# A change to a kernel

A Trainium2 kernel in raw Bass. Each change is traced through the code before it is run; then its result is given, and at the end why.

## The inputs

From the reference program:

~~~python
kernel_name = 'mk_seq_preln_d1_jaxref_r4_4ca510'
~~~

The reference program's inputs, by name, type and shape:

~~~text
L0_attn_hidden_states: float32 [2, 2048, 256]
L0_attn_w_qkv: float32 [768, 256]
L0_attn_b_qkv: float32 [768]
L0_ffn_ln1_w: float32 [256]
L0_ffn_ln1_b: float32 [256]
L0_ffn_ln2_w: float32 [256]
L0_ffn_ln2_b: float32 [256]
L0_ffn_conv_w: float32 [256, 1, 3]
L0_ffn_attn_w: float32 [256, 768]
L0_ffn_proj_w: float32 [256, 256]
L0_ffn_router_w: float32 [256, 4]
L0_ffn_expert_wv: float32 [4, 256, 2048]
L0_ffn_expert_proj: float32 [4, 1024, 256]
~~~

## The kernel

This version passes the check below. Parts that the changes do not touch are left out, as marked.

~~~python
import concourse.bass as bass
from concourse import mybir
from contextlib import ExitStack
FP32 = mybir.dt.float32
BF16 = mybir.dt.bfloat16
FP32R = mybir.dt.float32r
ALU = mybir.AluOpType
ACT = mybir.ActivationFunctionType
AX = mybir.AxisListType
B = 2
T = 2048
C = 256
P = 128
NT = T // P
CH = C // P
H = 16
D = C // H
HG = 4
NG = H // HG
QC = 512
NC = T // QC
TC = QC // P
VW = D + 1
# ... lines 24 to 27 left out
F = 4 * C
NE = B * NT + E4 - 1
# ... lines 30 to 34 left out
N = B * NT
class Phase:
    def __init__(self, nc, ctx, tag):
        self.nc, self.ctx, self.tag = nc, ctx, tag
    def sb(self, name, shape, dt):
        return self.ctx.enter_context(self.nc.sbuf_tensor(name + self.tag, shape, dt))
    def right(self, name, shape, dt):
        return self.ctx.enter_context(self.nc.sbuf_tensor(name + self.tag, shape, dt, side="right"))
    def sem(self, name):
        return self.ctx.enter_context(self.nc.semaphore(name + self.tag))
class Norm:
# ... lines 46 to 60 left out
    def add_rows(self, dve, X, n):
        return dve.bn_stats(self.st[:, n, :], X[:, n, :])
    def sum_up(self, dve, b, last):
# ... lines 64 to 71 left out
        dve.tensor_scalar(self.ve[:, 1, t], self.mv[:, t, 1], 1.0 + EPS, EPS * EPS, ALU.mult, ALU.add).then_inc(self.var_ready, 1)
# ... lines 73 to 90 left out
def local_phase(nc, PS, V, X, norm, later, src, w_dram, bias_c, bias_v, even_odd, identf, x_out):
    ctx = ExitStack()
    with ctx:
        ph = Phase(nc, ctx, "A")
        sb, sem = ph.sb, ph.sem
        G = N // TC
        R = 4
        NB = QC // HD
        W = sb("W", [P, CH, 3 * C], FP32)
        IDF = norm.IDF
# ... lines 101 to 115 left out
        mx = sb("mx", [P, R * NB], FP32)
        sm = sb("sm", [P, R * NB, HD], FP32)
        pr = sb("pr", [P, 2, R, 2, 2 * CH, P // HD, HD], FP32)
        yT = sb("yT", [P, HG, D, P], FP32)
        rd = sb("rd", [P, 2, TC, HG], FP32)
        yo = sb("yo", [P, 4, HG, TC, D], FP32)
        pT = PS[:, 0, 0:C].rearrange("p (c t) -> p c t", c=CH)
        pQ = PS[:, 1, :]
        pV = PS[:, 2, 0:C]
        pO = PS[:, 3, :]
        pY = [PS[:, i, :] for i in (2, 0)]
        pS = PS[:, 4:8, :]
        S3 = pS.rearrange("p r (n k) -> p (r n) k", k=HD)
        consts = sem("consts")
# ... lines 130 to 152 left out
        NU = HG * D // TC
        WEIGH = {(k, i): [TC * (k - 1) + i] for k in range(1, G + 1) for i in range(TC)}
        WEIGH.update({(NC + 1, i): [] for i in (0, 1)})
        WEIGH.update({(NC + 1, 2 + u): [TC * NC + 2 * u, TC * NC + 2 * u + 1] for u in (0, 1)})
        TURNS = {(NC + 1, 0): range(0, NU // 2), (NC + 1, 1): range(NU // 2, NU), (G, TC - 1): range(NU, 2 * NU)}
        block = ctx.enter_context(nc.Block())
        @block.sync
        def _(sp):
            for k in range(G):
                b, c = divmod(k, NC)
                sp.dma_start(X[:, TC * k:TC * (k + 1), :], src(b)[:, TC * c:TC * (c + 1), :]).then_inc(rows[k], 16)
            for dst, s in later:
                sp.dma_start(dst, s).then_inc(norm.loaded, 16)
            for k in range(G):
                b, c = divmod(k, NC)
                sp.wait_ge(x_ready, D // TC * (k + 1))
                sp.dma_start(x_out(b)[:, TC * c:TC * (c + 1), :], X[:, TC * k:TC * (k + 1), :]).then_inc(norm.x_stored, 16)
        @block.gpsimd
        def _(pool):
            pool.memset(V[:, :, :, D:VW], 1.0).then_inc(ones, 1)
            pool.memset(ZB[:, :], 0.0).then_inc(ones, 1)
            pool.memset(pr[:, :, :, :, :, :, :], 0.0).then_inc(ones, 1)
            for u in range(B * NU):
                g, q = divmod(u, D // TC)
                x = X[:, HG * g:HG * (g + 1), TC * D * q:TC * D * (q + 1)].rearrange("p j (s d) -> p j s d", d=D)
# ... lines 178 to 180 left out
        def _(act):
            act.dma_start(IDF[:, :], identf).then_inc(consts, 16)
            act.dma_start(W[:, :, :], w_dram).then_inc(consts, 16)
            act.dma_start(BC[:, :, :], bias_c).then_inc(consts, 16)
            act.dma_start(BV[:, :], bias_v).then_inc(consts, 16)
            act.dma_start(EO[:, :], even_odd).then_inc(consts, 16)
# ... lines 187 to 190 left out
            def rows_out(n):
                k, i = divmod(n, TC)
# ... lines 193 to 197 left out
            def heads_out(k, u):
                a, f = divmod(u, CH)
# ... lines 200 to 212 left out
            def values_out(n):
# ... lines 214 to 217 left out
                act.activation(yT[:, :, :, P // D * i:P // D * (i + 1)].rearrange("p g s a -> p g a s"),
                               pO.rearrange("p (g a s) -> p g a s", g=HG, s=D), ACT.Copy).then_inc(yt_ready, 1)
            act.wait_ge(consts, N_CONST)
# ... lines 221 to 236 left out
            norm.root(act, 0)
        @block.vector
        def _(dve):
# ... lines 240 to 244 left out
            def variances(k):
                dve.wait_ge(rows[k], 16)
                t = slice(TC * k, TC * (k + 1))
                for n in range(TC * k, TC * (k + 1)):
                    last = dve.bn_stats(st[:, n, :], X[:, n, :])
# ... lines 250 to 254 left out
            def inverses(k):
# ... lines 256 to 258 left out
            def normalise(n):
                if n >= 4:
                    dve.wait_ge(tp_done, n - 3)
                dve.tensor_scalar(hn[:, n % 4, :], X[:, n, :], mv[:, n, 0:1], rs[:, n:n + 1],
                                  ALU.subtract, ALU.mult).then_inc(hn_ready, 1)
            def values(n):
                dve.wait_ge(v_done, n + 1)
                dve.tensor_tensor(V[:, n, :, 0:D], pV.rearrange("p (h d) -> p h d", h=H),
                                  BV[:, :].rearrange("p (h d) -> p h d", h=H), ALU.add).then_inc(v_ready, 1)
            def subtract(k):
# ... lines 269 to 271 left out
                link(dve.reduce_max(mx[:, :], S3, AX.X))
                dve.tensor_tensor(sm[:, :, :], S3, mx[:, :].unsqueeze(2).broadcast_to([P, R * NB, HD]), ALU.subtract)\
# ... lines 274 to 285 left out
            def results(u):
                dve.wait_ge(y_done, u + 1)
                o = pY[u % 2].rearrange("p (s j w) -> p s j w", s=TC, j=HG)
# ... lines 289 to 291 left out
                dve.tensor_tensor(yo[:, u % 4, :, :, :].rearrange("p j s d -> p s j d"), o[:, :, :, 0:D],
                                  rd[:, u % 2, :, :].unsqueeze(3).broadcast_to([P, TC, HG, D]), ALU.mult).then_inc(y_ready, 1)
            dve.wait_ge(consts, N_CONST)
            dve.tensor_scalar(BQ[:, :], BC[:, 0, :], D ** -0.5, None, ALU.mult).then_inc(bias_ready, 1)
            dve.tensor_tensor(BK[:, :, :], BC[:, 1, :].unsqueeze(2).broadcast_to([P, CH, 2]),
                              EO[:, :].unsqueeze(1).broadcast_to([P, CH, 2]), ALU.mult).then_inc(bias_ready, 1)
            dve.wait_ge(ones, 3)
            variances(0)
            inverses(0)
# ... lines 301 to 303 left out
            for k in range(-2, G + 1):
                for i in range(TC):
                    n = TC * (k + 2) + i + 2
                    if n < N:
                        if n % TC == 0:
                            inverses(n // TC)
# ... lines 310 to 318 left out
                    if k == G and i == 0:
                        dve.wait_ge(x_ready, NU)
                        for m in range(NT):
                            last = norm.add_rows(dve, X, m)
                        norm.sum_up(dve, 0, last)
# ... lines 324 to 328 left out
        def _(pe):
# ... lines 330 to 339 left out
            def heads(k, u):
                a, f = divmod(u, CH)
# ... lines 342 to 349 left out
            def values(n):
                k, i = divmod(n, TC)
# ... lines 352 to 358 left out
            def scores(k):
# ... lines 360 to 373 left out
            def weigh(n):
                k, i = divmod(n, TC)
# ... lines 376 to 381 left out
                for f in range(CH):
                    for r in range(R):
                        for e in range(2):
                            h = 2 * R * f + 2 * r + e
                            g, j = divmod(h, HG)
                            last = pe.matmul(pO[HD * j:HD * j + VW, g * P:(g + 1) * P], V[:, n, h, :],
                                             pr[:, i // 2, r, i % 2, 2 * f + e, :, :].rearrange("p j q -> p (j q)"), start=True, stop=True)
                last.then_inc(pv_done, 1)
            def turn_back(u, v_begun, t_begun):
                b, v = divmod(u, NU)
                g, q = divmod(v, D // TC)
# ... lines 393 to 399 left out
                for s in range(TC):
                    last = pe.transpose(pY[u % 2][:, s * P:(s + 1) * P], yT[:, g, TC * q + s, :], IDF[:, :])
                last.then_inc(y_done, 1)
            pe.wait_ge(consts, N_CONST)
            pe.wait_ge(ones, 3)
            pe.matmul(pO, ZB[:, 0:P], ZB[:, :], start=True, stop=True)
            for k in range(-2, G + 1):
                if 0 <= k < G:
                    scores(k)
# ... lines 409 to 418 left out
def project_phase(nc, PS, V, X, norm, con, pt, stacks):
    ctx = ExitStack()
    with ctx:
        ph = Phase(nc, ctx, "PB")
        sb, sem = ph.sb, ph.sem
        W, RC, RS, LW, LB, CW = con.W, con.RC, con.RS, con.LW, con.LB, con.CW
        IDF, mv, rs = norm.IDF, norm.mv, norm.rs
        hT = sb("hT", [P, CH, B, T + 2], FP32)
# ... lines 427 to 433 left out
        pT = [PS[:, i, 0:CH * P].rearrange("p (c t) -> p c t", c=CH) for i in (0, 1)]
        pQ = [PS[:, i, :] for i in (2, 3)]
        pV = [PS[:, i, 0:C] for i in (4, 5)]
        pP = [PS[:, i, :].rearrange("p (n t) -> p n t", n=4) for i in (6, 7)]
# ... lines 438 to 458 left out
        def _(sp):
            for k in range(N // TC):
                b, c = divmod(k, NC)
                sp.wait_ge(pbd_ready, TC * (k + 1))
                sp.wait_ge(pba_ready, TC * (k + 1))
                sp.dma_start(pt[b].rearrange("n p t -> p n t")[:, :, c * QC:(c + 1) * QC], PB[:, k % 2, :, :].bitcast(FP32))\
                  .then_inc(pt_stored[k % 2], 16)
                if 0 < k <= NC:
                    sp.wait_ge(pt_stored[(k - 1) % 2], 16 * ((k - 1) // 2 + 1))
                    for dst, rows in stacks(k - 1):
                        sp.dma_start(dst, rows).then_inc(norm.stk_loaded[0], 16)
            for i in range(2):
                sp.wait_ge(pt_stored[i], 16 * (N // TC // 2))
            sp.wait_ge(norm.x_stored, 16 * B * NC)
        @block.gpsimd
        def _(pool):
# ... lines 475 to 484 left out
        def _(act):
            def normalise(n):
# ... lines 487 to 490 left out
                act.activation(hn[:, n % 4, :], X[:, n, :], ACT.Identity, scale=rs[:, 1, n:n + 1], bias=shift[:, n:n + 1]).then_inc(hn_ready, 1)
            def evacuate(n):
                b, i = divmod(n, NT)
# ... lines 494 to 499 left out
            def values(n):
                act.wait_ge(qkv_done, n + 1)
                act.activation(V[:, n, :, 0:D], pV[n % 2].rearrange("p (h d) -> p h d", h=H), ACT.Copy).then_inc(v_ready, 1)
            def parts_out(n):
                k, i = divmod(n, TC)
# ... lines 505 to 508 left out
            act.wait_ge(norm.loaded, con.N_CONST)
# ... lines 510 to 512 left out
            for s in range(N + LP + 1):
# ... lines 514 to 521 left out
                if s == ROOTS:
                    norm.root(act, 1)
        @block.vector
        def _(dve):
# ... lines 526 to 530 left out
            def shifts(b):
                t = slice(NT * b, NT * (b + 1))
                link(norm.invert(dve, b))
                dve.scalar_tensor_tensor(out=shift[:, t], in0=mv[:, t, 0], scalar=-1.0, in1=rs[:, 1, t], op0=ALU.mult, op1=ALU.mult)\
                   .then_inc(shift_ready, 1)
            def convolve(k):
                b, q = divmod(k, NC)
# ... lines 538 to 540 left out
                for tap in range(3):
                    for c in range(CH):
                        dst = hc[:, k % 2, c, :]
                        past = hT[:, c, b, q * QC + tap:(q + 1) * QC + tap]
                        if tap == 0:
                            last = dve.tensor_scalar(dst, past, CW[:, c, 0:1], None, ALU.mult)
                        else:
                            last = dve.scalar_tensor_tensor(out=dst, in0=past, scalar=CW[:, c, tap:tap + 1], in1=dst,
                                                            op0=ALU.mult, op1=ALU.add)
# ... lines 550 to 552 left out
            def rotate(n):
# ... lines 554 to 562 left out
                for lo in (0, half):
                    hi = half - lo
                    dve.tensor_tensor(rb4[:, :, :, lo:lo + half], s4[:, :, :, hi:hi + half],
                                      RS[:, i, :, lo:lo + half].unsqueeze(2).broadcast_to([P, 2, H, half]), ALU.mult)
                dve.tensor_tensor(ra4, s4, RC[:, i, :, :].unsqueeze(2).broadcast_to([P, 2, H, D]), ALU.mult)\
                   .then_inc(ro_ready, 1)
            def parts_out(n):
                k, i = divmod(n, TC)
# ... lines 571 to 576 left out
            dve.wait_ge(norm.loaded, con.N_CONST)
            dve.wait_ge(zeroed, 1)
            shifts(0)
            for s in range(-AHEAD, N + LP):
                if 0 <= s < SUMS:
                    for m in (2 * s, 2 * s + 1):
                        last = norm.add_rows(dve, X, NT + m)
                if s == SUMS - 1:
                    norm.sum_up(dve, 1, last)
                if s == INVERSES:
                    shifts(1)
                    link(dve.tensor_tensor(norm.nb[:, :], mv[:, :, 0], rs[:, 0, :], ALU.mult))
                    link(dve.tensor_scalar(norm.nb[:, :], norm.nb[:, :], -1.0, None, ALU.mult))
# ... lines 590 to 596 left out
        def _(pe):
# ... lines 598 to 604 left out
            def project(n):
                k, i = divmod(n, TC)
# ... lines 607 to 624 left out
            pe.wait_ge(norm.loaded, con.N_CONST)
# ... lines 626 to 633 left out
def stack_loads(pt, stk, g, c):
    b, hg = divmod(g, NG)
    half, r0 = divmod(hg * HG * D, P)
    t = slice(c * QC, (c + 1) * QC)
    loads = []
    for n in range(len(PARTS_Q)):
        for a in range(2):
            part = (PARTS_Q, PARTS_K)[a][n]
            rows = pt[b, 4 * part + 2 * a + half, r0:r0 + HG * D, t].rearrange("(j x d) t -> x d j t", x=2, d=D)
            for x in range(2):
                r = R_BASE[x] + n * D
                loads.append((stk[:, :, :, :].bitcast(FP32)[r:r + D, a, :, t], rows[x]))
    return loads
class Results:
    def __init__(self, nc, ctx, V, dram, inverses):
        ph = Phase(nc, ctx, "Y")
        self.N = B * NG * NC
        self.CHUNKS = [2, 0, 3, 1]
        self.dram = dram
        self.inverses = inverses
# ... lines 654 to 656 left out
        self.YT = [V[:, NT * b:NT * (b + 1), :, :].rearrange("p n h w -> p (n h w)")[:, 0:CH * T].rearrange("p (c t) -> p c t", c=CH)
                   for b in range(B)]
# ... lines 659 to 665 left out
        self.loaded = [[ph.sem(f"loaded{b}{c}") for c in range(NC)] for b in range(B)]
    def collect(self, sp, n):
        sp.wait_ge(self.ready, n + 1)
        sp.wait_ge(self.den_free, max(1, n))
        for j in range(HG):
# ... lines 671 to 674 left out
    def put_inverses(self, sp, n):
        sp.wait_ge(self.inverted, n + 1)
        sp.dma_start(self.inverses[n % 2].rearrange("j (p t) -> (j p) t", p=HD), self.SUM[:, n % 2, :]).then_inc(self.inverses_put, 16)
    def spread(self, sp, n):
        sp.wait_ge(self.inverses_put, 16 * (n + 1))
        for j in range(HG):
            sp.dma_start(self.DEN[HD * j:HD * j + D, n % 2, :],
                         self.inverses[n % 2, j:j + 1, :].broadcast_to([D, QC])).then_inc(self.den_put[n % 2], 16)
    def scale(self, pool, n):
        pool.wait_ge(self.den_put[n % 2], 64 * (n // 2 + 1))
        pool.tensor_tensor(self.OT[:, n % 2, :], self.OT[:, n % 2, :], self.DEN[:, n % 2, :], ALU.mult).then_inc(self.den_free, 1)
    def store(self, sp, n):
        g, q = divmod(n, NC)
        b, hg = divmod(g, NG)
        c = self.CHUNKS[q]
        half, r0 = divmod(hg * HG * D, P)
        sp.wait_ge(self.den_free, n + 2)
        for j in range(HG):
            sp.dma_start(self.dram[b, half, r0 + D * j:r0 + D * (j + 1), c * QC:(c + 1) * QC],
                         self.OT[HD * j:HD * j + D, n % 2, :]).then_inc(self.stored[n % 2], 16)
    def wait_stored(self, sp, n):
        for i in range(2):
            sp.wait_ge(self.stored[i], 64 * ((n - i + 1) // 2))
# ... lines 698 to 704 stand in the diff
        sb, sem = ph.sb, ph.sem
        GG = B * NG
        E = HG
        LEAD = 21
        PVLAG = 2
        STACKS = 16
        NPAR = 2
        PAST = 9
        CHUNKS = [2, 0, 3, 1]
# ... lines 714 to 721 left out
        STEPS = [(c, kt, max(0, kt - TC * c) * P) for c in CHUNKS
                 for kt in spread(range(TC * c), range(TC * c, TC * (c + 1)), of_steps)]
        PAIRS = [(c, i, k, p) for c in CHUNKS
                 for i, k in spread([(i, k) for i in range(TC) for k in range(c)], [(i, c) for i in reversed(range(TC))], of_pairs)
                 for p in range(HG // 2)]
        NS = len(STEPS)
        assert len(PAIRS) == 2 * NS
        BEGIN = [min(s for s in range(NS) if STEPS[s][0] == c) for c in CHUNKS]
        LAST = [max(s for s in range(NS) if STEPS[s][0] == c) for c in CHUNKS]
        TAKEN = [max(n for n in range(2 * NS) if PAIRS[n][0] == c) // 2 - LEAD for c in CHUNKS]
        MROW = {t + 2: q for q, t in enumerate(TAKEN)}
        RESULT = {s + PVLAG + 2: q for q, s in enumerate(LAST)}
# ... lines 734 to 747 stand in the diff
        def masked(kind, g, m):
            return kind == "scores" and PAIRS[m][0] == PAIRS[m][2]
# ... lines 750 to 776 stand in the diff
        consts = sem("consts")
        masks = sem("masks")
        zeroed = sem("zeroed")
        on_ready = sem("on_ready")
        ones_put = sem("ones_put")
        stk_loaded = norm.stk_loaded
# ... lines 783 to 789 stand in the diff
        pv_done = sem("pv_done")
        early_done = sem("early_done")
        N_LOAD = 2 * 2 * len(PARTS_Q) * NC
        block = ctx.enter_context(nc.Block())
        @block.sync
        def _(sp):
            def background(s):
                g, r = divmod(s, NS)
                if r < STACKS and g + 1 < GG:
                    if r == 0 and g + 1 >= NPAR:
                        sp.wait_ge(s_done, E * NS * (g + 2 - NPAR))
                    sp.wait_ge(s_done, max(1, E * s))
                    loads = [load for c in range(NC) for load in stack_loads(pt, stk[(g + 1) % NPAR], g + 1, c)]
                    for dst, rows in loads[r * N_LOAD // STACKS:(r + 1) * N_LOAD // STACKS]:
                        sp.dma_start(dst, rows).then_inc(stk_loaded[(g + 1) % NPAR], 16)
                elif later:
                    sp.wait_ge(s_done, E * s)
                    dst, rows = later.pop(0)
                    sp.dma_start(dst, rows).then_inc(early_done, 16)
                elif constants:
                    sp.wait_ge(s_done, E * s)
                    dst, rows = constants.pop(0)
# ... lines 812 to 821 stand in the diff
                    sp.wait_ge(m_loaded, 64 * n)
# ... lines 823 to 835 stand in the diff
            later = list(early)
            n_early = len(later)
# ... lines 838 to 846 stand in the diff
                for g, q in results_of(s - 5):
                    res.put_inverses(sp, NC * g + q)
                for g, q in results_of(s - 6):
                    res.spread(sp, NC * g + q)
                for g, q in results_of(s - PAST):
                    res.store(sp, NC * g + q)
                if 0 <= s < NS * GG:
                    background(s)
            res.store(sp, res.N - 2)
            sp.wait_ge(early_done, 16 * n_early)
# ... lines 857 to 863 stand in the diff
                for x in range(2):
                    r = R_BASE[x] + R_MAX
                    pool.dma_start(stk32[g][r:r + 1, 1, :, :].rearrange("o p (n q) -> o (p n) q", q=QC),
                                   ON.unsqueeze(1).broadcast_to([1, HG // 2 * NC, QC])).then_inc(ones_put, 16)
            pool.wait_ge(ones_put, 16 * 2 * NPAR)
            for n in range(res.N - 1):
                res.scale(pool, n)
        @block.scalar
        def _(act):
            act.wait_ge(zeroed, 1)
            act.wait_ge(masks, 3)
            for s in range(NS * GG + PVLAG + 2):
                for e in range(E):
                    if s < NS * GG:
                        off = STEPS[s % NS][2]
# ... lines 879 to 883 left out
                    if e == 0:
                        g, r = divmod(s - PVLAG - 1, NS)
                        if r in LAST and g >= 0:
                            n = NC * g + LAST.index(r)
                            act.wait_ge(pv_done, NS * g + r + 1)
                            if n >= 2:
                                act.wait_ge(res.stored[n % 2], 64 * (n // 2))
                            act.activation(OT[:, n % 2, :], pO, ACT.Copy).then_inc(res.ready, 1)
        @block.vector
        def _(dve):
            def take_scores(g, m, n):
                c, i, k, p = PAIRS[m]
                q = NC * g + CHUNKS.index(c)
                dve.wait_ge(m_put, n + 1)
# ... lines 898 to 917 stand in the diff
            for kind, g, m in order:
# ... lines 919 to 930 stand in the diff
                res.invert(dve, n)
        @block.tensor
# ... lines 933 to 946 stand in the diff
                w = width(c, i, k)
                out = pM[n % 2]
                for x in range(2):
                    r = rows_of(x, R_MAX)
                    last = pe.matmul(out[:, x, 0:w], stk[g % NPAR][r, 0, p, qt * P:(qt + 1) * P],
                                     stk[g % NPAR][r, 1, p, k * QC:k * QC + w], start=True, stop=k != c)
                if k == c:
                    pe.wait_ge(masks, 3)
                    for x in range(2):
                        r = rows_of(x, P // 2)
                        pe.matmul(out[:, x, w - P:w], HV[r, 0, :], MQ[r, 0, :], start=False, stop=False)
                    for x in range(2):
# ... lines 959 to 976 stand in the diff
                if heads[0] == 0 and r in BEGIN:
                    pe.wait_ge(m_loaded, 64 * (NC * g + CHUNKS.index(c) + 1))
                diagonal = kt >= TC * c
                for e in heads:
                    n = E * s + e
                    if n >= 3:
                        pe.wait_ge(e_done, n - 2)
                    rows = rows_of(e % 2, R_MAX + 1)
                    last = pe.matmul(pS[n % 3][:, off:QC], stk[g % NPAR][rows, 1, e // 2, kt * P:(kt + 1) * P],
# ... lines 986 to 995 left out
            def weigh(s, half):
                g, r = divmod(s, NS)
                b, hg = divmod(g, NG)
                c, kt, off = STEPS[r]
                if half == 0:
                    pe.wait_ge(e_done, E * (s + 1))
                    if r in BEGIN:
                        pe.wait_ge(res.ready, NC * g + CHUNKS.index(c))
# ... lines 1004 to 1009 left out
                for j in range(HG):
                    last = pe.matmul(pO[HD * j:HD * j + VW, cols], V[:, NT * b + kt, HG * hg + j, :],
# ... lines 1012 to 1014 left out
            for s in range(FIRST, END):
# ... lines 1016 to 1019 left out
                items = beside(s)
                now = 0 <= s < NS * GG
                late = 0 <= s - PVLAG < NS * GG
                begins = late and (s - PVLAG) % NS in BEGIN
                for t in items[:1]:
                    item(*t)
                if now:
                    score(s, (0, 1))
                if late and not begins:
                    weigh(s - PVLAG, 0)
                for t in items[1:2]:
                    item(*t)
                if now:
# ... lines 1033 to 1040 stand in the diff
    ctx = ExitStack()
    with ctx:
        ph = Phase(nc, ctx, "C")
        sb, sem = ph.sb, ph.sem
        LG = mem.LG
        NR = 4
        LAG, BACK = 2, 9
        NV = 16
        PW, RW = mem.PW, mem.RW
        YY = sb("YY", [P, NV, C], FP32)
# ... lines 1051 to 1060 left out
        pP = [PS[:, i, 0:C] for i in range(NP_)]
        pH = [PS[:, i, 0:C].rearrange("p (c t) -> p c t", c=CH) for i in (4, 5)]
        pL = PS[:, 6, 0:N * E4]
# ... lines 1064 to 1080 left out
        def _(sp):
            def rows_in(k):
                t = slice(TC * k, TC * (k + 1))
                sp.dma_start(RES[:, t, :], x1d[:, t, :]).then_inc(x1_loaded[k], 16)
            rows_in(0)
            res.collect(sp, res.N - 1)
            rows_in(1)
            rows_in(2)
            res.put_inverses(sp, res.N - 1)
            res.wait_stored(sp, res.N - 1)
            for f in range(CH):
                res.load(sp, 1, f, 0)
            res.spread(sp, res.N - 1)
            rows_in(3)
            res.store(sp, res.N - 1)
            res.wait_stored(sp, res.N)
            for c in range(1, NC):
                for f in range(CH):
                    res.load(sp, 1, f, c)
                rows_in(NC + c - 1)
# ... lines 1101 to 1108 left out
        def _(pool):
            res.scale(pool, res.N - 1)
# ... lines 1111 to 1115 left out
        def _(act):
            act.wait_ge(mem.loaded, 16 * mem.n_loads)
            for n in range(N + BACK):
                k, i = divmod(n - BACK + 2, TC)
# ... lines 1120 to 1123 left out
                if n < N:
# ... lines 1125 to 1128 left out
                    act.activation(YY[:, n % NV, :], RES[:, n, :], ACT.Identity, scale=norm.rs[:, 0, n:n + 1],
                                   bias=norm.nb[:, n:n + 1]).then_inc(y0_ready, 1)
                m = n - BACK
                if m >= 0:
# ... lines 1133 to 1135 left out
                    for c in range(CH):
                        last = act.activation(hT[:, m % NR, c, :], pH[m % 2][:, c, :], ACT.Identity,
                                              scale=mem.LNW[:, c:c + 1], bias=mem.LNB[:, c:c + 1])
                    last.then_inc(hT_ready, 1)
        @block.vector
        def _(dve):
# ... lines 1142 to 1146 left out
            for s in range(N + TC + 1):
                if s == 3:
                    res.invert(dve, res.N - 1)
# ... lines 1150 to 1168 left out
                if 0 <= m < N:
                    dve.tensor_scalar(H2[:, m, :], YY[:, m % NV, :], mv[:, m, 0:1], rs[:, m:m + 1], ALU.subtract, ALU.mult)\
# ... lines 1171 to 1175 left out
        def _(pe):
            def project(n):
                b, i = divmod(n, NT)
                pe.wait_ge(res.loaded[b][i // TC], 16 * CH)
                if n >= NP_:
                    pe.wait_ge(y1_ready, n - NP_ + 1)
                for c in range(CH):
                    last = pe.matmul(pP[n % NP_], res.YT[b][:, c, i * P:(i + 1) * P], PW[:, c, :], start=(c == 0), stop=(c == CH - 1))
                last.then_inc(p_done, 1)
            def transposes_back(m):
# ... lines 1186 to 1188 left out
                for c in range(CH):
                    last = pe.transpose(pH[m % 2][:, c, :], H2[:, m, c * P:(c + 1) * P], mem.IDF[:, :])
# ... lines 1191 to 1196 left out
            pe.wait_ge(mem.loaded, 16 * mem.n_loads)
# ... lines 1198 to 1204 left out
def expert_phase(nc, PS, mem, wp, rows, out):
    ctx = ExitStack()
    with ctx:
        ph = Phase(nc, ctx, "D")
        sb, sem = ph.sb, ph.sem
        LG, WL = mem.LG, mem.WV
# ... lines 1211 to 1226 left out
        base = sb("base", [P, E4], FP32)
# ... lines 1228 to 1230 left out
        place = sb("place", [P, N], FP32)
# ... lines 1232 to 1251 left out
        pG = PS[:, 0:4, :].rearrange("p a b -> p (a b)")
        pU = PS[:, 4:6, :].rearrange("p a (b t) -> p (a b) t", t=P)
        pX = PS[:, 6, 0:C].rearrange("p (c t) -> p c t", c=CH)
        pD = PS[:, 7, 0:C]
        pA = PS[:, 0, 0:E4 * N]
        pB = PS[:, 1, 0:E4 * N]
        pI = PS[:, 2, 0:3 * NE]
# ... lines 1259 to 1263 left out
        pW = [PS[:, i, :] for i in (4, 5, 7)]
# ... lines 1265 to 1290 left out
        o_stored = mem.o_stored
# ... lines 1292 to 1295 left out
        def _(sp):
# ... lines 1297 to 1301 left out
        def _(pool):
# ... lines 1303 to 1311 left out
            for j in range(NE):
                pool.wait_ge(yo_ready, j + 1)
                pool.indirect_dma_start(out, bass.IndirectOffsetOnAxis(ap=dst[:, j:j + 1], axis=0),
                                        yo[:, j % 2, :], None, bounds_check=B * T - 1, oob_is_err=False)\
# ... lines 1316 to 1321 left out
        def _(act):
# ... lines 1323 to 1355 left out
        def _(dve):
# ... lines 1357 to 1361 left out
            dve.tensor_scalar(INEG[:, :], mem.IDF[:, :], -1.0, None, ALU.mult).then_inc(neg_ready, 1)
            dve.wait_ge(mem.loaded, 16 * mem.n_loads)
            link(dve.reduce_max(mxl[:, :], LG[:, :, :], AX.X))
            link(dve.tensor_tensor(ge[:, :, :], LG[:, :, :], mxl[:, :].unsqueeze(2).broadcast_to([P, N, E4]), ALU.is_ge))
            link(dve.tensor_tensor(ge[:, :, :], ge[:, :, :], mem.RANK[:, :].unsqueeze(1).broadcast_to([P, N, E4]), ALU.mult))
            link(dve.reduce_max(mxl[:, :], ge[:, :, :], AX.X))
# ... lines 1368 to 1370 left out
            link(dve.tensor_tensor_scan(inc2, mem.RESET[:, :], tot2, 0.0, ALU.mult, ALU.add))
# ... lines 1372 to 1375 left out
            link(dve.tensor_tensor_scan(ts[:, :], mem.ONE[:, 0:E4], nf[:, :], 0.0, ALU.mult, ALU.add))
            link(dve.tensor_tensor(ts[:, :], ts[:, :], nf[:, :], ALU.subtract))
            link(dve.tensor_scalar(base[:, :], ts[:, :], float(P), None, ALU.mult))
            link(dve.tensor_tensor(inc2, inc2, tot2, ALU.subtract))
            link(dve.tensor_tensor(inc2, inc2, pA, ALU.add))
            link(dve.tensor_tensor(inc_[:, :, :], inc_[:, :, :], base[:, :].unsqueeze(2).broadcast_to([P, E4, N]), ALU.add))
            link(dve.tensor_tensor(inc2, inc2, oh2, ALU.mult))
            link(dve.reduce_sum(slotf[:, :], inc_[:, :, :].rearrange("p e n -> p n e"), AX.X))
# ... lines 1384 to 1386 left out
            link(dve.scalar_tensor_tensor(out=place[:, :], in0=tilef[:, :], scalar=-float(P), in1=slotf[:, :], op0=ALU.mult, op1=ALU.add))
            link(dve.tensor_tensor(TL1[:, :, 0, :], mem.IOTA[:, 0:NE].unsqueeze(1).broadcast_to([P, N, NE]),
                                   tilef[:, :].unsqueeze(2).broadcast_to([P, N, NE]), ALU.is_equal))
            dve.tensor_scalar(TL1[:, :, 1, :], TL1[:, :, 0, :], mem.ROW[:, 0:1], None, ALU.mult).then_inc(one_hot, 1)
            dve.tensor_tensor(TL1[:, :, 2, :], TL1[:, :, 0, :], mem.IOTA[:, 0:N].unsqueeze(2).broadcast_to([P, N, NE]), ALU.mult)\
               .then_inc(one_hot, 1)
            for k in range(TC):
                t = slice(N // TC * k, N // TC * (k + 1))
                dve.tensor_tensor(PL1[:, t, :], mem.IOTA[:, :].unsqueeze(1).broadcast_to([P, N // TC, P]),
                                  place[:, t].unsqueeze(2).broadcast_to([P, N // TC, P]), ALU.is_equal).then_inc(one_hot, 1)
            link(dve.tensor_tensor(cmp_[:, :, :], mem.TILE[:, :].unsqueeze(2).broadcast_to([1, NE, E4 - 1]),
                                   ts[0:1, 1:E4].unsqueeze(1).broadcast_to([1, NE, E4 - 1]), ALU.is_ge))
            link(dve.reduce_sum(eidf[:, :], cmp_[:, :, :], AX.X))
# ... lines 1400 to 1402 left out
            link(dve.scalar_tensor_tensor(out=tokf[:, :], in0=inv[:, 2, :], scalar=float(P), in1=inv[:, 1, :], op0=ALU.mult, op1=ALU.add))
            dve.tensor_copy(src[:, :], tokf[:, :]).then_inc(src_ready, 1)
            link(dve.scalar_tensor_tensor(out=dstf[:, :], in0=inv[:, 0, :], scalar=-float(B * T), in1=tokf[:, :], op0=ALU.mult, op1=ALU.add))
            link(dve.tensor_scalar(dstf[:, :], dstf[:, :], float(B * T), None, ALU.add))
# ... lines 1407 to 1410 left out
            def xT_out(j):
# ... lines 1412 to 1415 left out
                for c in range(CH):
                    last = dve.tensor_scalar(xT[:, c, :], pX[:, c, :], mem.LNW[:, c:c + 1], mem.LNB[:, c:c + 1], ALU.mult, ALU.add)
# ... lines 1418 to 1434 left out
            for j in range(NE):
# ... lines 1436 to 1439 left out
                dve.tensor_tensor(u[:, :], sg[:, :], pG[:, F:2 * F], ALU.mult).then_inc(u_ready, 1)
# ... lines 1441 to 1447 left out
        def _(pe):
            pe.wait_ge(mem.loaded, 16 * mem.n_loads)
            pe.wait_ge(oh_ready, 1)
            pe.matmul(pA, mem.LOWER[:, :], oh2, start=True, stop=True)
            pe.matmul(pB, mem.ONE[:, :], oh2, start=True, stop=True).then_inc(cnt_done, 1)
            def low_part(i):
                pe.wait_ge(high_ready, HIGHS.index(i) + 1)
                for k in range(Q):
# ... lines 1456 to 1458 left out
                    pe.matmul(pW[m % 3], mem.IDF[:, :], part(WL32, i)[:, k * QC:(k + 1) * QC], start=True, stop=False)
# ... lines 1460 to 1469 left out
            def rows_in(j):
# ... lines 1471 to 1473 left out
                for c in range(CH):
                    last = pe.transpose(pX[:, c, :], xs[:, j % NX, c * P:(c + 1) * P], mem.IDF[:, :])
# ... lines 1476 to 1504 left out
            def hidden(j):
# ... lines 1506 to 1508 left out
                for f in range(F // P):
                    last = pe.transpose(pU[:, f, :], u[:, f * P:(f + 1) * P], mem.IDF[:, :])
# ... lines 1511 to 1534 left out
class Memory:
    def __init__(self, nc, ctx, norm, o_stored, projw, rw, ln2w, ln2b, rank, reset, lower, tiles, one, iota, row):
# ... lines 1537 to 1542 left out
        self.IDF = norm.IDF
        self.RANK = ph.right("RANK", [P, E4], FP32)
        self.RESET = ph.right("RESET", [P, E4 * N], FP32)
        self.LOWER = ph.right("LOWER", [P, P], FP32)
        self.ONE = ph.right("ONE", [P, P], FP32)
        self.IOTA = ph.right("IOTA", [P, P], FP32)
        self.ROW = ph.right("ROW", [P, 1], FP32)
        self.TILE = ph.right("TILE", [1, NE], FP32)
        self.o_stored = o_stored
        self.loaded = ph.sem("loaded")
        self.loads = [(self.PW[:, :, :], projw), (self.RW[:, :, :], rw), (self.LNW[:, :], ln2w), (self.LNB[:, :], ln2b),
                      (self.RANK[:, :], rank), (self.RESET[:, :], reset), (self.LOWER[:, :], lower),
# ... lines 1555 to 1561 stand in the diff
        def batch(t):
            r = t.rearrange("(b i p) c -> b p i c", b=B, p=P)
            return lambda b: r[b]
        def across(t):
            return t.rearrange("(n p) c -> p n c", p=P)
        norm = Norm(nc, ctx)
        values = ctx.enter_context(ExitStack())
        V = values.enter_context(nc.sbuf_tensor("V", [P, N, H, VW], FP32))
        inner = ctx.enter_context(ExitStack())
        with ExitStack() as front:
            X = front.enter_context(nc.sbuf_tensor("X", [P, N, C], FP32, side="right"))
            con = Projection(nc, front)
            later = [(con.W[:, :, :], wB), (con.RC[:, :, :, :], ropec), (con.RS[:, :, :, :], ropes),
                     (con.LW[:, :], ln1w), (con.LB[:, :], ln1b), (con.CW[:, :, :], cw)]
            local_phase(nc, PS, V, X, norm, later, batch(x), wA, bAc, bAv, eo, identf, batch(x1d))
            stk0 = inner.enter_context(nc.sbuf_tensor("stk0", [P, 2, HG // 2, T], FP32R))
            project_phase(nc, PS, V, X, norm, con, ptB, lambda c: stack_loads(ptB, stk0, 0, c))
        mem = Memory(nc, ctx, norm, o_stored, projw, rw, ln2w, ln2b, rank, reset, lower, tiles, one, iota, row)
        WV = ctx.enter_context(nc.sbuf_tensor("WV", [P, E4 * CH * 2 * F], FP32R, side="right"))
        step = CH * 2 * F
        WV32 = WV[:, :].bitcast(FP32)
        early = [(WV32[:, e * step + c * 2 * F + k * QC:e * step + c * 2 * F + (k + 1) * QC], wv[e][:, c, k * QC:(k + 1) * QC])
# ... lines 1584 to 1590 stand in the diff
        expert_phase(nc, PS, mem, wp, hr, out)
def kernel(**inputs):
    import ml_dtypes
    import numpy as np
    import concourse.bacc as bacc
    from concourse.bass_utils import run_bass_kernel_spmd as run
    def lay(name):
        return np.ascontiguousarray(inputs[name])
    def halves(w):
        return np.ascontiguousarray(w.reshape(CH, P, -1).transpose(1, 0, 2))
    def col(v):
        return np.ascontiguousarray(v.reshape(CH, P).T)
    inv = (1.0 / (10000.0 ** (np.arange(0, D, 2, dtype=np.float32) / np.float32(D)))).astype(np.float32)
    ang = (np.arange(T, dtype=np.float32)[:, None] * inv[None]).astype(np.float32)
# ... lines 1605 to 1616 left out
    arrays = {
        "x": lay("L0_attn_hidden_states").reshape(B * T, C),
        "wA": halves(np.ascontiguousarray(wq.T)),
# ... lines 1620 to 1623 left out
        "cw": halves(lay("L0_ffn_conv_w").reshape(C, 3)),
        "wB": halves(lay("L0_ffn_attn_w")),
        "ropec": table(cos), "ropes": table(sin),
        "mqk": row_halves(qk_mask), "mkq": row_halves(qk_mask.T),
        "identf": np.eye(P, dtype=np.float32), "identb": np.eye(P, dtype=np.float32).astype(bf),
        "halves": row_halves(np.eye(P, dtype=np.float32)),
    }
    arrays.update({
        "projw": halves(lay("L0_ffn_proj_w")), "rw": halves(lay("L0_ffn_router_w")),
        "ln2w": col(lay("L0_ffn_ln2_w")), "ln2b": col(lay("L0_ffn_ln2_b")),
        "wv": np.ascontiguousarray(lay("L0_ffn_expert_wv").reshape(E4, CH, P, 2 * F).transpose(0, 2, 1, 3)),
        "wp": np.ascontiguousarray(lay("L0_ffn_expert_proj").reshape(E4, F // P, P, C).transpose(0, 2, 1, 3)),
        "rank": np.ascontiguousarray(np.broadcast_to(np.arange(E4, 0, -1, dtype=np.float32)[None], (P, E4))),
        "reset": np.ascontiguousarray(np.broadcast_to((np.arange(E4 * N) % N != 0).astype(np.float32)[None], (P, E4 * N))),
        "lower": (r[:, None] < r[None]).astype(np.float32),
        "tiles": np.arange(NE, dtype=np.float32)[None],
        "one": np.ones((P, P), np.float32),
        "iota": np.ascontiguousarray(np.broadcast_to(np.arange(P, dtype=np.float32)[None], (P, P))),
        "row": np.arange(P, dtype=np.float32)[:, None].copy(),
    })
# ... lines 1644 to 1650 stand in the diff
    build(nc, *args)
    res = run(nc, [{k + "_dram": a for k, a in arrays.items()}], core_ids=[0])
    return res.results[0]["out_dram"].reshape(B, T, C)
~~~

## The check

Each version is built for the chip and then run in the instruction-level simulator with its race detector on. The run must end, and the outputs must be finite and agree with the reference within bounds. A version can fail by a data race, a semaphore race, a deadlock, NaN or inf, wrong values, a read of memory that it has not written, or a refusal by the build. The simulator fills memory that was never written with NaN and refuses most reads of bytes that still belong to an earlier tile.

## Change 1, to the kernel above

~~~diff
--- before.py
+++ after.py
@@ -698,7 +698,7 @@
     def load(self, sp, b, f, c):
         t = slice(c * QC, (c + 1) * QC)
         sp.dma_start(self.YT[b][:, f, t], self.dram[b, f, :, t]).then_inc(self.loaded[b][c], 16)
-def attend_causal(nc, PS, V, norm, mem, res, stk0, pt, mask_q, mask_k, identb, halves, early):
+def attend_causal(nc, PS, V, norm, mem, res, stk0, pt, mask_q, mask_k, rows_max, halves, early):
     ctx = ExitStack()
     with ctx:
         ph = Phase(nc, ctx, "TB")
@@ -734,14 +734,13 @@
         def width(c, i, k):
             return min(QC, P * (TC * c + i + 1) - QC * k)
         def beside(s):
-            items = []
-            if 0 <= s + LEAD < NS * GG:
-                g, r = divmod(s + LEAD, NS)
-                items += [("scores", g, n) for n in (2 * r, 2 * r + 1)]
-            for base in range(s // NS * NS - NS, s // NS * NS + 3 * NS, NS):
-                if 0 <= base < NS * GG and s - base in MROW:
-                    items.append(("maxima", base // NS, MROW[s - base]))
-            return items
+            if not 0 <= s + LEAD < NS * GG:
+                return []
+            g, r = divmod(s + LEAD, NS)
+            return [("scores", g, n) for n in (2 * r, 2 * r + 1)]
+        def maxima_of(s):
+            return [(base // NS, MROW[s - base]) for base in range(s // NS * NS - NS, s // NS * NS + 3 * NS, NS)
+                    if 0 <= base < NS * GG and s - base in MROW]
         def results_of(s):
             return [(base // NS, RESULT[s - base]) for base in range(s // NS * NS - NS, s // NS * NS + NS, NS)
                     if 0 <= base < NS * GG and s - base in RESULT]
@@ -750,27 +749,23 @@
         FIRST, END = -LEAD, NS * GG + PVLAG + 2
         order = [item for s in range(FIRST, END) for item in beside(s)]
         place = {item: n for n, item in enumerate(order)}
-        n_taken = [sum(kind == "scores" for kind, _, _ in order[:n]) for n in range(len(order) + 1)]
         inverses = {}
         for s in range(NS * GG):
             for g, q in results_of(s):
                 near = [item for d in range(2, 5) for item in beside(s + d) if item[0] == "scores"]
                 if near:
                     inverses[min(near, key=lambda item: width(*PAIRS[item[2]][:3]))] = NC * g + q
-        n_turned = [n - n_taken[n] for n in range(len(order) + 1)]
         stk = [stk0, sb("stk1", [P, 2, HG // 2, T], FP32R)]
         stk32 = [t[:, :, :, :].bitcast(FP32) for t in stk]
         PR = sb("PR", [P, NP, QC], FP32)
         OT, DEN = res.OT, res.DEN
-        IDB = sb("IDB", [P, P], BF16)
         HV = sb("HV", [P, 2, P], BF16)
         MQ = sb("MQ", [P, 2, P], BF16)
         MK = sb("MK", [P, 2, P], BF16)
         ZB = sb("ZB", [P, QC], BF16)
         ON = PR[0:1, 0, :]
         mx = sb("mx", [P, 2, HG, TC, NC], FP32)
-        nmb = sb("nmb", [P, 2, HG * TC], BF16)
-        nmr = sb("nmr", [HG * TC, 2, P], FP32)
+        mm = sb("mm", [P, 2, HG * TC], FP32)
         pM = [PS[:, 2 * i:2 * i + 2, :] for i in range(2)]
         pS = [PS[:, i, :] for i in (4, 5, 6)]
         pO = PS[:, 7, :]
@@ -783,7 +778,7 @@
         m_put = sem("m_put")
         m_got = sem("m_got")
         nm_ready = sem("nm_ready")
-        nmr_ready = sem("nmr_ready")
+        m_stored = sem("m_stored")
         m_loaded = sem("m_loaded")
         s_done = sem("s_done")
         e_done = sem("e_done")
@@ -812,10 +807,14 @@
                     sp.dma_start(dst, rows).then_inc(mem.loaded, 16)
                 elif g > NG and halves_ahead:
                     values_ahead(s)
-            def maxima(g, q):
+            def put_maxima(g, q):
+                n = NC * g + q
+                sp.wait_ge(nm_ready, n + 1)
+                sp.dma_start(rows_max[n % 2].rearrange("r p -> p r"), mm[:, n % 2, :], allow_slow_non_contiguous=True).then_inc(m_stored, 16)
+            def take_maxima(g, q):
                 n = NC * g + q
                 c = CHUNKS[q]
-                sp.wait_ge(nmr_ready, n + 1)
+                sp.wait_ge(m_stored, 16 * (n + 1))
                 if g >= NPAR:
                     sp.wait_ge(s_done, E * NS * (g - NPAR + 1))
                 if n:
@@ -823,13 +822,12 @@
                 for e in range(HG):
                     r = R_BASE[e % 2] + R_MAX
                     sp.dma_start(stk32[g % NPAR][r:r + 1, 0, e // 2, c * QC:(c + 1) * QC],
-                                 nmr[TC * e:TC * (e + 1), n % 2, :]).then_inc(m_loaded, 16)
+                                 rows_max[n % 2, TC * e:TC * (e + 1), :]).then_inc(m_loaded, 16)
             def values_ahead(s):
                 sp.wait_ge(pv_done, NS * NG)
                 res.wait_stored(sp, NC * NG)
                 sp.wait_ge(s_done, E * s)
                 res.load(sp, 0, *halves_ahead.pop(0))
-            sp.dma_start(IDB[:, :], identb).then_inc(consts, 16)
             sp.dma_start(OT[:, 0, 0:2 * P].rearrange("p (x t) -> p x t", x=2), halves).then_inc(consts, 16)
             sp.dma_start(OT[:, 1, 0:2 * P].rearrange("p (x t) -> p x t", x=2), mask_q).then_inc(consts, 16)
             sp.dma_start(OT[:, 1, 2 * P:4 * P].rearrange("p (x t) -> p x t", x=2), mask_k).then_inc(consts, 16)
@@ -838,9 +836,10 @@
             constants = list(mem.loads)
             halves_ahead = [(f, c) for c in range(NC) for f in range(CH)]
             for s in range(FIRST, END):
-                for kind, g, q in beside(s):
-                    if kind == "maxima":
-                        maxima(g, q)
+                for g, q in maxima_of(s + 1):
+                    put_maxima(g, q)
+                for g, q in maxima_of(s - 3):
+                    take_maxima(g, q)
                 for g, q in results_of(s):
                     if NC * g + q < res.N - 1:
                         res.collect(sp, NC * g + q)
@@ -857,7 +856,7 @@
         @block.gpsimd
         def _(pool):
             pool.memset(ZB[:, :], 0.0).then_inc(zeroed, 1)
-            pool.memset(ON, 1.0).then_inc(on_ready, 1)
+            pool.memset(ON, -1.0).then_inc(on_ready, 1)
             pool.memset(DEN[:, :, :], 1.0).then_inc(res.den_free, 1)
             pool.wait_ge(on_ready, 1)
             for g in range(NPAR):
@@ -898,20 +897,13 @@
                 dve.reduce_max(mx[:, q % 2, 2 * p:2 * p + 2, i, k], pM[n % 2][:, :, 0:width(c, i, k)], AX.X).then_inc(m_got, 1)
             def maxima(g, c, n):
                 q = NC * g + CHUNKS.index(c)
-                dve.wait_ge(m_got, n_taken[n])
-                if q >= 2:
-                    dve.wait_ge(nmr_ready, q - 1)
-                dve.reduce_max(nmb[:, q % 2, :], mx[:, q % 2, :, :, 0:c + 1].rearrange("p j i k -> p (j i) k"), AX.X).then_inc(nm_ready, 1)
-            def take_maxima(g, q, n):
-                q = NC * g + q
-                dve.wait_ge(m_put, n + 1)
+                dve.wait_ge(m_got, n)
                 if q >= 2:
                     dve.wait_ge(m_loaded, 64 * (q - 1))
-                dve.tensor_scalar(nmr[:, q % 2, :], pM[n % 2][:, 0, :].bitcast(BF16)[0:HG * TC, 0:P], -1.0, None, ALU.mult)\
-                   .then_inc(nmr_ready, 1)
+                dve.reduce_max(mm[:, q % 2, :], mx[:, q % 2, :, :, 0:c + 1].rearrange("p j i k -> p (j i) k"), AX.X).then_inc(nm_ready, 1)
             first_masked = next(item for item in order if masked(*item))
             def put_masks():
-                dve.wait_ge(consts, 64)
+                dve.wait_ge(consts, 48)
                 dve.tensor_copy(HV[:, :, :].rearrange("p x t -> p (x t)"), OT[:, 0, 0:2 * P]).then_inc(masks, 1)
                 dve.tensor_copy(MQ[:, :, :].rearrange("p x t -> p (x t)"), OT[:, 1, 0:2 * P]).then_inc(masks, 1)
                 dve.tensor_copy(MK[:, :, :].rearrange("p x t -> p (x t)"), OT[:, 1, 2 * P:4 * P]).then_inc(masks, 1)
@@ -919,12 +911,9 @@
                 n = place[kind, g, m]
                 if (kind, g, m) == first_masked:
                     put_masks()
-                if kind == "scores":
-                    take_scores(g, m, n)
-                    if m + 1 == 2 * NS or PAIRS[m + 1][0] != PAIRS[m][0]:
-                        maxima(g, PAIRS[m][0], n + 1)
-                else:
-                    take_maxima(g, m, n)
+                take_scores(g, m, n)
+                if m + 1 == 2 * NS or PAIRS[m + 1][0] != PAIRS[m][0]:
+                    maxima(g, PAIRS[m][0], n + 1)
                 if (kind, g, m) in inverses:
                     res.invert(dve, inverses[kind, g, m])
             for n in range(len(inverses), res.N - 1):
@@ -933,14 +922,10 @@
         def _(pe):
             def rows_of(x, n):
                 return slice(R_BASE[x], R_BASE[x] + n)
-            def banks_free(n):
-                if n >= 2 and order[n - 2][0] == "scores":
-                    pe.wait_ge(m_got, n_taken[n - 1])
-                elif n >= 2:
-                    pe.wait_ge(nmr_ready, n_turned[n - 1])
             def score_max(g, m, n):
                 c, i, k, p = PAIRS[m]
-                banks_free(n)
+                if n >= 2:
+                    pe.wait_ge(m_got, n - 1)
                 if m == 0:
                     pe.wait_ge(stk_loaded[g % NPAR], 16 * N_LOAD * (g // NPAR + 1))
                 qt = TC * c + i
@@ -959,18 +944,8 @@
                         r = rows_of(x, P // 2)
                         last = pe.matmul(out[:, x, w - P // 2:w], HV[r, 1, :], MQ[r, 1, P // 2:P], start=False, stop=True)
                 last.then_inc(m_put, 1)
-            def turn_maxima(g, q, n):
-                q = NC * g + q
-                banks_free(n)
-                pe.wait_ge(nm_ready, q + 1)
-                pe.wait_ge(consts, 64)
-                pe.transpose(pM[n % 2][:, 0, :].bitcast(BF16)[0:HG * TC, 0:P], nmb[:, q % 2, :], IDB[:, :]).then_inc(m_put, 1)
             def item(kind, g, m):
-                n = place[kind, g, m]
-                if kind == "scores":
-                    score_max(g, m, n)
-                else:
-                    turn_maxima(g, m, n)
+                score_max(g, m, place[kind, g, m])
             def score(s, heads):
                 g, r = divmod(s, NS)
                 c, kt, off = STEPS[r]
@@ -1033,8 +1008,6 @@
                     score(s, (2, 3))
                 if late and not begins:
                     weigh(s - PVLAG, 1)
-                for t in items[2:]:
-                    item(*t)
                 if begins:
                     weigh(s - PVLAG, 0)
 def router_phase(nc, PS, mem, norm, res, x1d, rows_out):
@@ -1555,7 +1528,7 @@
                       (self.ONE[:, :], one), (self.TILE[:, :], tiles), (self.IOTA[:, :], iota), (self.ROW[:, :], row)]
         self.n_loads = len(self.loads)
 def build(nc, x, wA, bAc, bAv, eo, ln1w, ln1b, cw, wB, ropec, ropes, mqk, mkq, identf, identb, halves, projw, rw, ln2w, ln2b, wv, wp,
-          rank, reset, lower, tiles, one, iota, row, ptB, x1d, yT, inverses, hr, out):
+          rank, reset, lower, tiles, one, iota, row, ptB, x1d, yT, rows_max, inverses, hr, out):
     with ExitStack() as ctx:
         PS = ctx.enter_context(nc.psum_tensor("PS", [P, 8, QC], FP32))
         o_stored = [ctx.enter_context(nc.semaphore(f"o_stored{i}")) for i in range(2)]
@@ -1584,7 +1557,7 @@
                  for e in range(E4) for c in range(CH) for k in range(2 * F // QC)]
         mem.WV = WV
         res = Results(nc, values, V, yT, inverses)
-        attend_causal(nc, PS, V, norm, mem, res, stk0, ptB, mqk, mkq, identb, halves, early)
+        attend_causal(nc, PS, V, norm, mem, res, stk0, ptB, mqk, mkq, rows_max, halves, early)
         inner.close()
         router_phase(nc, PS, mem, norm, res, across(x1d), across(hr))
         values.close()
@@ -1644,7 +1617,7 @@
     nc = bacc.Bacc("TRN2", target_bir_lowering=False, num_devices=1)
     args = [nc.dram_tensor(k + "_dram", a.shape, mybir.dt.from_np(a.dtype), kind="ExternalInput").ap() for k, a in arrays.items()]
     args.append(nc.dram_tensor("ptB_dram", (B, 8, P, T), FP32, kind="Internal").ap())
-    for k, shape in (("x1d", (B * T, C)), ("yT", (B, CH, P, T)), ("inverses", (2, HG, QC)), ("hr", (B * T, 2 * C))):
+    for k, shape in (("x1d", (B * T, C)), ("yT", (B, CH, P, T)), ("rows_max", (2, HG * TC, P)), ("inverses", (2, HG, QC)), ("hr", (B * T, 2 * C))):
         args.append(nc.dram_tensor(k + "_dram", shape, FP32, kind="Internal").ap())
     o = nc.dram_tensor("out_dram", (B * T, C), FP32, kind="ExternalOutput").ap()
     args.append(o)
~~~

### Trace

Step 1. The diff, in order.
- `attend_causal` takes `rows_max` instead of `identb`.
- `beside(s)` returns only "scores" items. The new `maxima_of(s)` lists the chunks by `MROW`.
- `n_taken` and `n_turned` go. `IDB`, `nmb` and `nmr` go. `mm` [P, 2, 16] FP32 is added.
- Semaphore `nmr_ready` becomes `m_stored`.
- SP: `put_maxima` sends `mm[:, n % 2, :]` to DRAM `rows_max[n % 2]`. `take_maxima` reads it back into the R_MAX row of `stk32`. One constant load goes. The loop calls puts at `maxima_of(s + 1)` and takes at `maxima_of(s - 3)`.
- Pool: `ON` is -1.0 instead of 1.0.
- DVE: `maxima` writes `mm`. `take_maxima` goes, and `put_masks` waits 48.
- PE: `banks_free` and `turn_maxima` go, `score_max` waits `m_got` n - 1, and `items[2:]` goes.
- `build` and `kernel`: `rows_max` (2, 16, 128) joins the DRAM tensors.

Step 2. Arguments. The DRAM loop appends x1d, yT, rows_max, inverses, hr after ptB, then out. `build` names `ptB, x1d, yT, rows_max, inverses, hr, out`. The orders agree. `identb` is still a parameter of `build`, merely unused. `rows_max[n % 2].rearrange("r p -> p r")` is [128, 16], the shape of `mm[:, n % 2, :]`. The SBUF side takes its partitions from dim 0. The DRAM side has 2048 four-byte runs, and 128 partitions over 16 engines is far under the descriptor limit. `allow_slow_non_contiguous=True` is given for exactly this form.

Step 3. The sign. Before, the row held -max against ones. Now it holds +max (`reduce_max` into `mm`) against `ON` of -1.0. The product is -max both ways. `score_max` uses `rows_of(x, R_MAX)`, which excludes the row, so the maxima pass is unaffected.

Step 4. PE and DVE counts. `order` now holds only scores, one `m_got` increment per item. PE at item n reuses `pM[n % 2]`, last read by item n - 2, and waits `m_got` >= n - 1, which means items 0..n-2 are read. That closes. DVE calls `maxima(g, c, n + 1)` after item n and waits `m_got` >= n + 1, its own finished reductions. That closes too. Constants: three loads of 16 make 48. No step has more than two items, so dropping `items[2:]` loses nothing.

Step 5. Where puts and takes fall. Pairs per chunk are 8(c + 1), so for CHUNKS [2, 0, 3, 1] they number 24, 8, 32, 16, and NS = 40. The last pair indices are 23, 31, 63, 79. Halved, less LEAD 21, TAKEN is -10, -6, 10, 18. MROW keys are TAKEN + 2: -8, -4, 12, 20. A put runs at key - 1, so -9, -5, 11, 19 relative to the group's base. A take runs at key + 3, so -5, -1, 15, 23.

Step 6. Do two puts overlap on `m_stored`? At s = -9, SP waits `nm_ready` >= 1 and issues put 0, `.then_inc(m_stored, 16)`. Steps -8 to -6 contain no maxima and no background work (`if 0 <= s`). At s = -5 the first loop is `for g, q in maxima_of(s + 1)`, argument -4, so put 1 is issued after `nm_ready` >= 2. Only then does the second loop, argument -8, run take 0 with `sp.wait_ge(m_stored, 16 * (n + 1))`, that is 16. Both puts have been issued against one semaphore before the first wait on it.

Step 7. Is put 0's completion ordered before put 1 by anything? Put 1 is held only by `nm_ready`, incremented by DVE's reduction for q = 1. That reduction waits `m_got`, and `m_loaded` only `if q >= 2`. Neither depends on put 0 having landed. Both puts go through the SP queue, but the Trainium skill's DMA page says that completion is not FIFO per issuing engine, and that with two DMAs in flight on one semaphore a wait for 16·(k+1) can pass before DMA k has landed, since DMA k+1's early engine increments fill the count. So the 16 at take 0 may be partly put 1's. The wait can be met by different increments, and `rows_max[0]` may then be read while put 0 still writes it. The question ends in a fault.

Step 8. Does it recur? For group 1, base 40, put 4 is at s = 31 and put 5 at s = 35, ahead of take 4 in the same step. The intervening background waits are on `s_done`, not `m_stored`. DVE's reduction for q = 5 waits `m_loaded` 64 · 4, which covers takes 0 to 3 only. So the pair overlaps in every group. For q = 2 and 3, put 2 is at 11 with take 2 at 15 before put 3 at 19, and take 1 at -1 precedes put 2; these are clean.

Step 9. Contrast with the similar `inverses_put`. RESULT is 15, 19, 35, 43; puts are at +5 and spreads at +6, so no second put falls between. `pt_stored` is split by `k % 2`. `m_loaded` is shared but `sp.wait_ge(m_loaded, 64 * n)` separates the takes. `m_stored` alone has an unseparated pair.

Step 10. Reuse of `mm` and `rows_max`. DVE at q waits `m_loaded` 64(q - 1), so take q - 2 is done before slot q % 2 is rewritten, and put q follows `nm_ready` q + 1. This holds provided take q - 2 truly followed its own put, which step 7 denies for q - 2 = 0 and 4.

Step 11. Deadlock. PE needs chunk maxima at steps 0, 12, 16, 32; the takes sit at -5, -1, 15, 23 of SP's loop. SP reaches 15 after `background(14)`, which needs `s_done` 56, reached before PE's step 16. The reduction for q = 2 at PE step 10 needs take 0 at -5. For q = 4 at PE step 30 it needs take 2 at 15. No cycle appears.

Step 12. Weighing. Indices, signs, shapes, bank reuse and progress close. The `m_stored` wait for 16 with two unordered puts behind it is met first, at the very first take, and its ambiguity does not depend on the schedule since both issues precede the wait in SP's program. A data race on `rows_max[0]` is its consequence. The forecast is a semaphore race at take 0. The remaining doubt is whether the detector treats two DMAs on one queue as ordered.

Verdict before the run: it fails with a semaphore race (chance of passing: 10 in 100).

### Result

The version failed with a semaphore race.

~~~text
SemaphoreRace: SP (I-4708) waits for semaphore $182 m_storedTB >= 16, which can be met by SP (I-4704) (incremented it to 16) and also by SP (I-4706) (incremented it to 32): on hardware the wait may pass after either.
~~~

## Trying a fix

Step 6 found it: I-4704 is put 0, taking m_storedTB to 16, I-4706 is put 1, taking it to 32, and I-4708 is take 0's wait for 16. Running the takes before the puts within a step places put 1 behind that wait, and put 5 behind take 4's, without another semaphore.

~~~diff
--- before.py
+++ after.py
@@ -837,8 +837,8 @@
             halves_ahead = [(f, c) for c in range(NC) for f in range(CH)]
             for s in range(FIRST, END):
+                for g, q in maxima_of(s - 3):
+                    take_maxima(g, q)
                 for g, q in maxima_of(s + 1):
                     put_maxima(g, q)
-                for g, q in maxima_of(s - 3):
-                    take_maxima(g, q)
                 for g, q in results_of(s):
                     if NC * g + q < res.N - 1:
~~~

SP's order becomes put 0, take 0, put 1, take 1, put 2, take 2, put 3, take 3, and the same in each group, so every put is issued after the wait for the previous one. Take 0 needs nothing from put 1, so no cycle is added, and DVE's wait on m_loaded still guards both slots. No semaphore or space is added. What remains is a fault the early stop hid, such as a slow-layout DMA or a value error. Chance of passing: 87 in 100.

The patched version passed the check.

The passing run confirms that moving the takes ahead of the puts removes the semaphore race, and that no other fault the check catches was behind it; the patched version was not run on a chip. It cures the fault and keeps the whole change. It gives up one overlap: the first two puts of a group, such as 0 and 1 or 4 and 5, can no longer be in flight together, although they use different slots. One semaphore per slot, chosen by `n % 2` as `pt_stored` is, would keep that overlap, since SP issues put n + 2 only after take n's wait; that form was not run.

## Why change 1 failed

The deciding rule is in the message and in the Trainium skill's DMA page: DMAs on one queue need not complete in issue order, and two in flight on one semaphore can fill each other's count. Before the change the maxima reached SP through `nmr_ready`, a DVE increment, with no DMA ahead of the take. On a chip, take 0 could read `rows_max[0]` before put 0 has landed, so harm is possible; no chip run is shown.

The trace in hindsight. The forecast was right, and by the real cause. Steps 5 to 7 decided it, and they recount correctly, as do step 8's 31 and 35 for group 1. Step 5's counts assume that `spread`, whose definition is left out, keeps every item; the printed assert on `PAIRS` checks only the total ratio. Step 11's progress argument rests partly on left-out PE lines, and the patched version's pass fits it. Step 12's doubt is settled: for this wait the checker does not order the increments of put 0 and put 1, although both DMAs are on one queue. The `rows_max[0]` race named as a consequence goes with the repair.

To carry over. When two DMAs increment one semaphore and a wait counts only the first, list the issue steps and check that the second is ordered after that wait or after the first's completion. If it is ordered after neither, its increments can meet the wait, even when both DMAs are on one queue.
